# A change to a kernel

A Trainium2 kernel in raw Bass. Each change is traced through the code before it is run; then its result is given, and at the end why.

## The inputs

From the reference program:

~~~python
kernel_name = 'mk_decoder_preln_d2_seqx_r4_ca5b38'
~~~

The reference program's inputs, by name, type and shape:

~~~text
x: float32 [8, 112, 512]
ctx_2048: float32 [8, 375, 512]
mask_Bx1xSxS_fk0: float32 [8, 1, 112, 112]
mask_BxS2_bk0: bool [8, 375]
L0_attn_Wq: float32 [512, 32, 64]
L0_attn_bq: float32 [32, 64]
L0_attn_Wk: float32 [512, 8, 64]
L0_attn_bk: float32 [8, 64]
L0_attn_Wv: float32 [512, 8, 64]
L0_attn_bv: float32 [8, 64]
L0_attn_Wo: float32 [32, 64, 512]
L0_attn_bo: float32 [512]
L0_attn_sinks: float32 [32]
L0_xattn_Wq: float32 [512, 512]
L0_xattn_Wk: float32 [512, 512]
L0_xattn_Wv: float32 [512, 512]
L0_xattn_Wo: float32 [512, 512]
L0_xattn_gate: float32 [1, 32, 1, 1]
L0_ffn_router_logits: float32 [512, 8]
L0_ffn_gating_einsum: float32 [8, 2, 512, 512]
L0_ffn_linear: float32 [8, 512, 512]
L0_ffn_per_expert_scale: float32 [8]
L0_ffn_router_scale: float32 [512]
L1_attn_Wq: float32 [2048, 512]
L1_attn_Wk_down: float32 [64, 512]
L1_attn_Wk_up: float32 [512, 64]
L1_attn_Wv_down: float32 [96, 512]
L1_attn_Wv_up: float32 [512, 96]
L1_attn_k_anchor: float32 [512]
L1_attn_v_anchor: float32 [512]
L1_attn_Wo: float32 [512, 2048]
L1_ffn_amp_w: float32 [512, 512]
L1_ffn_amp_b: float32 [512]
L1_ffn_ph_w: float32 [512, 512]
L1_ffn_ph_b: float32 [512]
L1_ffn_ent_w: float32 [2, 512, 2048]
L1_ffn_ent_b: float32 [2, 2048]
L1_ffn_ent_pw: float32 [2, 2048, 512]
L1_ffn_ent_pb: float32 [2, 512]
L1_ffn_path_w: float32 [2, 2, 512, 512]
L1_ffn_path_b: float32 [2, 2, 512]
L1_ffn_phase: float32 [2, 2, 512]
L1_ffn_ln3_g: float32 [2, 512]
L1_ffn_ln3_b: float32 [2, 512]
L1_ffn_ln4_g: float32 [2, 512]
L1_ffn_ln4_b: float32 [2, 512]
~~~

## The kernel

This version passes the check below. Parts that the changes do not touch are left out, as marked.

~~~python
from contextlib import ExitStack
import numpy as np
import concourse.bass as bass
from concourse import mybir
F32 = mybir.dt.float32
U8 = mybir.dt.uint8
U32 = mybir.dt.uint32
ALU = mybir.AluOpType
ACT = mybir.ActivationFunctionType
AX = mybir.AxisListType
NBATCH = 8
S = 112
D = 512
SC = 375
KC = 125
UB = 2
NU = NBATCH // UB
UT = UB * S
# ... lines 19 to 32 left out
    def up(self, name, key, by=1):
        self.n[name] = self.n.get(name, 0) + by
        assert (name, key) not in self.value, (name, key)
        self.value[name, key] = self.n[name]
        return self.of(name), by
    def landed(self, name, key):
        return self.up(name, key, 16)
    def at(self, name, key):
        return (self.of(name), 0) if self.counting else (self.of(name), self.counted[name, key])
    def again(self):
        self.counted, self.value, self.n, self.counting = self.value, {}, {}, False
class Waits:
    def __init__(self, e):
        self.e, self.seen = e, {}
    def wait_ge(self, sem, value):
        if value > self.seen.get(sem.name, 0):
            self.seen[sem.name] = value
            self.e.wait_ge(sem, value)
class Counted:
    def then_inc(self, *a):
        return self
# ... lines 54 to 60 stand in the diff
    due = 0.0
    for s in main:
        out.append(s)
        spent += cost(s)
        while k < len(fill) and due + cost(fill[k]) * every / 2 <= spent:
            out.append(fill[k])
            due += cost(fill[k]) * every
            k += 1
    return out + fill[k:]
CST = {}
def constants():
    parts = []
    def add(name, a):
        at = sum(p.shape[1] for p in parts)
        CST[name] = (at, a.shape[1])
        parts.append(a.astype(np.float32))
# ... lines 77 to 89 stand in the diff
    c0, s0 = np.cos(ang), np.sin(ang)
    add("q0cos", c0 * f(0.125))
    add("q0sin", s0 * f(0.125))
    add("k0cos", c0)
# ... lines 94 to 100 stand in the diff
    add("kxsin", s1)
    inv = f(1.0) / np.power(f(10000.0), np.arange(0, 128, 2, dtype=f) / f(128))
    ang = (t[:, None] * inv[None, :]).astype(f).T[p % 64]
# ... lines 104 to 106 left out
    spread = np.zeros((128, 512), f)
# ... lines 108 to 115 left out
    add("lower", np.tile((SLOTS * (np.arange(8)[None, :] < np.arange(8)[:, None])).reshape(1, 64), (128, 1)))
    add("first", np.tile(SLOTS * np.arange(8), (128, 1)))
# ... lines 118 to 137 stand in the diff
def rows(st, bs):
    return [("stats", st, b) for b in bs] + [("scale", st, b) for b in bs] + [("turn", st, b) for b in bs]
def norms(st, bs):
    return [("stats", st, b) for b in bs] + [("scale", st, b) for b in bs]
def turns(st, bs):
    return [("turn", st, b) for b in bs]
# ... lines 144 to 151 left out
    at = [(m // 4, m % 4) if 0 <= m < 4 * NU else None for m in (n, n - 1, n - 2)]
# ... lines 153 to 171 left out
        for which in range(2):
# ... lines 173 to 186 left out
def attendx():
    gaps = []
    for n in range(len(TASKS) + 3):
        turns, tail, mine = [], [], shifts(n)
# ... lines 191 to 222 left out
def cross():
    out, gaps = [], attendx()
    for b in range(NBATCH):
        fill = context(b + 1) + [("load", "ct", b + 2)] * (b + 2 < NBATCH) + [("vx", b + 1)] if b + 1 < NBATCH else [("load", "front", j) for j in (1, 2, 0)]
        if b % UB == 0 and b // UB + 1 < NU:
            nxt = projectx(b // UB + 1)
            if b + 5 < NBATCH:
                nxt = norms(1, (b + 4, b + 5)) + nxt + turns(1, (b + 4, b + 5))
            first, nxt = nxt[:len(nxt) // 2], nxt[len(nxt) // 2:]
# ... lines 232 to 257 left out
def experts():
# ... lines 259 to 262 left out
    for j in range(NBLK + 1):
# ... lines 264 to 271 left out
        if j == NBLK - 2:
            out += [("load", "back", 0), ("load", "w1q", 3)]
        if j == NBLK - 1:
# ... lines 275 to 282 stand in the diff
    out = []
    if here:
        out += [("s1", *here), ("c1", *here, 0)]
    if behind:
        out += [("p1", *behind, r) for r in range(2)]
    if here:
        out.append(("c1", *here, 1))
    if last:
        out.append(("w1", *last))
    if behind:
        out += [("v1", *behind, r) for r in range(2)]
    if here:
        out.append(("d1", *here))
    return out
def pace1(step):
# ... lines 298 to 342 left out
def build_order():
# ... lines 344 to 346 left out
    kq, begin = [("kq0", 0, c) for c in range(10)], attend0(0)
# ... lines 348 to 350 left out
    for u in range(NU - 1):
        nxt = project0(u + 1)
        if u + 2 < NU:
            bs = (2 * u + 4, 2 * u + 5)
            if u == 0:
                out += nxt[:4]
                nxt = nxt[4:]
            nxt = norms(0, bs) + nxt[:4] + turns(0, bs) + nxt[4:]
        else:
            nxt = norms(1, (0, 1)) + nxt[:4] + turns(1, (0, 1)) + norms(1, (2, 3)) + nxt[4:] + turns(1, (2, 3))
        out += spread([s for n in range(u == 0, 4) for s in attend0(4 * u + n)], nxt, pace0)
    out += [("load", "wx", n) for n in range(4)] + [("load", "ct", 0)]
# ... lines 363 to 387 stand in the diff
    steps, fill = products(), readout()
    n, m = steps.index(("ent", 1, 14, 0)), fill.index(("v5", NBATCH - 1)) + 1
# ... lines 390 to 418 left out
ANY = (4, 5, 6, 7)
LOW = (4, 5, 6)
ALL = tuple(range(8))
def psum_use(step, late):
    k, a = step[0], step[1:]
    if k == "turn":
        at = {0: ALL if a[1] < 2 else ANY, 1: ANY if a[1] < 2 else LOW, 2: LOW, 3: ANY, 4: (5, 6, 7),
              5: (4 + a[1] % 2,)}[a[0]]
# ... lines 427 to 436 left out
    if k == "p0":
        return ANY, 1, [("odd_out", step)]
    if k in ("v0", "p1", "v1"):
# ... lines 440 to 452 stand in the diff
        return anyx, 1, [(("even_out", "odd_out")[a[1] % 2], step)]
    if k == "xs":
# ... lines 455 to 500 left out
    bank, past = {}, {}
# ... lines 502 to 506 left out
        may, count, events = psum_use(step, late)
# ... lines 508 to 510 left out
        bank[step] = got
# ... lines 512 to 516 left out
RSIZE = 18784
LQS, LOS = [1, 2, 6, 8], [0, 3, 4, 9]
GROUPS = [(3, 7, 8), (0, 1, 2), (4, 6, 9)]
def program(nc, a, out):
    with ExitStack() as ctx:
        def sb(name, shape, dt=F32):
            return ctx.enter_context(nc.sbuf_tensor(name, shape, dt))
        sems = Sems(lambda name: ctx.enter_context(nc.semaphore(name)))
        up, at, landed = sems.up, sems.at, sems.landed
        order = build_order()
        bank_of, past_of = place(order)
        PS = ctx.enter_context(nc.psum_tensor("PS", [128, 8, 512], F32))
        x = sb("x", [128, NBATCH, D])
        xT = sb("xT", [128, 4, NBATCH * S])
        W = sb("W", [128, WSLOTS, 2048])
# ... lines 532 to 538 stand in the diff
        veps = sb("veps", [128, NBATCH])
        mhalf = sb("mhalf", [128, 16])
        xn = sb("xn", [128, 2, D])
        small = sb("small", [128, 2, 5, 32])
# ... lines 543 to 552 left out
        def C(name, lo=0, hi=128):
            at_, n = CST[name]
            return cst[lo:hi, at_:at_ + n]
        def CL(name):
            at_, n = COLS[name]
            return col[:, at_:at_ + n]
        def RW(name, hi=S):
            at_, n = ROWS[name]
            return row[0:hi, at_:at_ + n]
        ident = C("ident")
        place_ = [0]
        def carve(n):
            o = place_[0]
            place_[0] += n
            assert place_[0] <= RSIZE, place_[0]
# ... lines 568 to 573 stand in the diff
            return t.rearrange("p (b n) -> p b n", b=UB)
# ... lines 575 to 596 left out
        RT = carve(9 * UT).rearrange("p (z k n) -> p z k n", z=3, k=3)
# ... lines 598 to 628 left out
        rt = R[:, RSIZE - 9 * D - 24 * 64:RSIZE - 9 * D].rearrange("p (z n) -> p z n", z=24)
# ... lines 630 to 636 left out
        ys_rows = nc.dram_tensor("ys_rows", (NBLK * SLOTS, D), F32, kind="Internal").ap()
# ... lines 638 to 653 stand in the diff
        M5 = carve(2 * 1536).rearrange("p (z t n) -> p z t n", z=2, t=3)
# ... lines 655 to 659 left out
        mu = row[:, 0:8 * SC // 4].bitcast(U8)
# ... lines 661 to 694 left out
        def bcol(c):
            return slice(c * S, (c + 1) * S)
# ... lines 697 to 703 left out
        def x_ready(st_, b):
            u, i = b // UB, b % UB
            if st_ == 0:
# ... lines 707 to 713 stand in the diff
            if k == "kq0" and c < 2:
                bk = CL("bk")
                return K[z][:, c], "k0cos", "k0sin", [bk[:, 2 * c + n:2 * c + n + 1] for n in range(2)], T4a
            if k == "kq0":
                bq, c = CL("bq"), c - 2
                return Q[z][:, c], "q0cos", "q0sin", [bq[:, 2 * c + n:2 * c + n + 1] for n in range(2)], T4a
            if k == "ku":
                bk = CL("kanch")
# ... lines 722 to 728 left out
        lp_slot = {s: n % 4 for n, s in enumerate(lps)}
# ... lines 730 to 732 left out
        rt_slot = {s: n % 3 for n, s in enumerate(rts)}
        rt_past = {s: rts[n - 3] for n, s in enumerate(rts) if n >= 3}
        def out_of(step, which):
            return at(("even_out", "odd_out")[which % 2], step)
        def tensor(e, w):
            def bank(step):
                for ev in past_of[step]:
                    w.wait_ge(*at(*ev))
                return bank_of[step][0]
# ... lines 742 to 759 left out
            def kq0(u, c):
                m = bank(("kq0", u, c))
                tok = rows_of(0, u)
                w.wait_ge(*at("d_w0k", 0) if c < 2 else at(f"d_q{(c - 2) // 2}", "w0q"))
                for ab in range(2):
                    for k in range(4):
                        lo = ((c % 2) * 2 + ab) * 128
# ... lines 767 to 812 left out
            def pj(u, c, which):
                m = bank(("pj", u, c, which))
                tok = rows_of(1, u)
                w.wait_ge(*at(f"d_q{which}", "wx"))
                for k in range(4):
# ... lines 818 to 828 stand in the diff
                w.wait_ge(*at("d_q2", "wx"))
                for k in range(4):
                    o = e.matmul(PS[0:S, m, :], xT[:, k, bcol(b)], Wx[2][:, k, :], start=k == 0, stop=k == 3)
                o.then_inc(*up("proj", ("vx", b)))
            def ck(b, c):
# ... lines 834 to 840 left out
            def cv(b, t):
# ... lines 842 to 848 left out
            def xs(b, c):
# ... lines 850 to 859 left out
            def xc(b, c, par):
# ... lines 861 to 869 left out
            def xt(b, c, par):
# ... lines 871 to 876 left out
            def xct(b, c, par, t_):
# ... lines 878 to 915 left out
            def xw(b):
# ... lines 917 to 922 left out
            def route():
# ... lines 924 to 930 left out
            def rank():
# ... lines 932 to 941 left out
            def bt(j):
# ... lines 943 to 947 left out
            def gu(j):
# ... lines 949 to 957 left out
            def dn(j):
                m = bank(("dn", j))
                w.wait_ge(*at("gate", (j,)))
# ... lines 961 to 965 left out
            def td(u, n):
                m = bank(("td", u, n))
# ... lines 968 to 974 stand in the diff
                w.wait_ge(*at("td", (u, 0)))
                for ab in range(2):
                    lo = (c * 2 + ab) * 128
# ... lines 978 to 986 stand in the diff
                w.wait_ge(*at(f"d_q{c // 2}", "w1q"))
# ... lines 988 to 991 left out
                o.then_inc(*up("proj", ("kq1", u, c)))
            def s1(u, n):
# ... lines 994 to 1004 left out
            def p1(u, n, r):
# ... lines 1006 to 1010 left out
                t.then_inc(*up("p_turned", ("p1", u, n, r)))
            def v1(u, n, r):
                m = bank(("v1", u, n, r))
# ... lines 1014 to 1029 stand in the diff
                w.wait_ge(*at("xT", (4, b)))
                w.wait_ge(*at(f"d_c5t{b % 2}", b))
# ... lines 1032 to 1040 left out
            def v5(b):
# ... lines 1042 to 1072 left out
            def prod(n, l, part, t):
                m = bank(("prod", n, l, part, t))
                w.wait_ge(*at("xT", ("h", n)))
                if part == 0:
                    for n_ in (0, 1) if l else (1,):
                        w.wait_ge(*out_of(("wc", l, 2), n_))
                else:
                    w.wait_ge(*at("path", (l, 2)))
                wk = W[:, (7, 9)[l] if part == 0 else 1 + l, :].rearrange("p (k n) -> p k n", k=4)
                for k in range(4):
# ... lines 1083 to 1090 stand in the diff
                if step[0] in do:
                    do[step[0]](*step[1:])
        def vector(e, w):
# ... lines 1094 to 1106 left out
            def scale(st_, b):
# ... lines 1108 to 1142 left out
                e.tensor_tensor(sm[:, 2, hs], sm[:, 1, hs], RW("sinks")[:, 16 * g + 8 * h:16 * g + 8 * h + 8],
                                ALU.add).then_inc(*up("sink", (u, n, h)))
            def d0(u, n, h):
# ... lines 1146 to 1158 left out
            def v0(u, n, a):
                if a:
                    w.wait_ge(*at("values", ("v0", u, n, a)))
                    e.tensor_copy(OT[:, n % 2, 4:8, :], by4(PS[:, bank_of["v0", u, n, a][0], 0:448])).then_inc(
                        *up("odd_out", ("v0", u, n, a)))
            def add(step, b, before):
                w.wait_ge(*at("attended", step))
                w.wait_ge(*before)
                e.tensor_tensor(x[0:S, b, :], x[0:S, b, :], PS[0:S, bank_of[step][0], :], ALU.add).then_inc(*up("x", step))
            def w0(u, n):
# ... lines 1169 to 1180 stand in the diff
                    e.tensor_copy(KcT[b % 2][:, c, :], PS[:, bank_of["ck", b, c][0], 0:SC]).then_inc(
                        *up("odd_out", ("ck", b, c)))
            def cv(b, t):
                if t % 2:
                    w.wait_ge(*at("context", ("cv", b, t)))
                    w.wait_ge(*at("zeros", f"c{b % 2}"))
                    e.tensor_copy(pairs(Vc[b % 2][0:KC, t, :]), by_pair(PS[0:KC, bank_of["cv", b, t][0], :])).then_inc(
# ... lines 1188 to 1217 left out
            def xt(b, c, par):
# ... lines 1219 to 1222 left out
            def xct(b, c, par, t_):
# ... lines 1224 to 1353 left out
                e.tensor_tensor(r8(11), r8(7), RW("pes").unsqueeze(1).to_broadcast([S, 8, 8]), ALU.mult).then_inc(*own())
# ... lines 1355 to 1360 left out
            def wr():
                w.wait_ge(*at("d_cst", 0))
                for k in range(4):
                    e.tensor_scalar(wr2[:, k, :], CL("wr")[:, 8 * k:8 * k + 8], CL("rscale")[:, k:k + 1], None,
                                    ALU.mult).then_inc(*up("wr2", k))
            def bt(j):
# ... lines 1367 to 1369 left out
                e.tensor_copy(BT[:, j % 2, :, :], by4(PS[:, bank_of["bt", j][0], :])).then_inc(*up("bT", (j,)))
            def gu(j):
# ... lines 1372 to 1375 left out
                e.tensor_tensor(GA[:, j % 2, :, :], by4(GS), by4(PS[:, bank_of["gu", j][1], :]), ALU.mult).then_inc(
                    *up("gate", (j,)))
            def mix(b):
                w.wait_ge(*at("weights", 0))
                for n in range(2):
                    w.wait_ge(*at(f"d_get{b % 4}", (b, 1)))
                    if n:
                        w.wait_ge(*at("half", b))
                    e.scalar_tensor_tensor(x[0:S, b, :], G[0:S, 2 * (b % 4) + n, :], rt[0:S, 23, 8 * n + b:8 * n + b + 1],
# ... lines 1385 to 1392 stand in the diff
                sm = ls[0:S, n % 3]
                v3 = LS[0:S, zz, :].rearrange("p (h n) -> p h n", h=8)
                if piece == 0:
                    w.wait_ge(*at("scores", ("s1", u, n)))
                    e.tensor_tensor(LS[0:S, zz, :].rearrange("p (r j n) -> p r j n", r=2, j=4),
                                    PS[0:S, m:m + 2, 0:448].rearrange("p r (j n) -> p r j n", j=4),
                                    C("causal", 0, S).unsqueeze(1).unsqueeze(1).to_broadcast([S, 2, 4, S]), ALU.add).then_inc(
# ... lines 1400 to 1405 left out
            def d1(u, n):
# ... lines 1407 to 1411 left out
                e.tensor_tensor(v3, v3, sm[:, 2, :].unsqueeze(2).to_broadcast([S, 8, S]), ALU.mult).then_inc(
                    *up("scaled1", (u, n)))
            def p1(u, n, r):
                if r:
                    w.wait_ge(*at("p_turned", ("p1", u, n, r)))
                    e.tensor_copy(LP[0:S, lp_slot["p1", u, n, r], :], PS[0:S, bank_of["p1", u, n, r][0], 0:448]).then_inc(
                        *up("odd_out", ("p1", u, n, r)))
# ... lines 1419 to 1429 stand in the diff
                w.wait_ge(*at("values", ("v1", NU - 2, 3, 1)))
                e.tensor_copy(MF[0:S, :, :], mu[0:S, :].rearrange("p (b n) -> p b n", b=8)).then_inc(*up("ent_sum", "mask"))
                w.wait_ge(*at("ent_sum", "mask"))
# ... lines 1433 to 1489 left out
                e.scalar_tensor_tensor(x[0:S, b, :], PS[0:S, bank_of["v5", b][0], :], s5[0:S, b, 2:3], x[0:S, b, :],
                                       ALU.mult, ALU.add).then_inc(*up("x", ("v5", b)))
# ... lines 1492 to 1555 left out
                e.tensor_scalar(nsink[:, :], row[:, ROWS["sinks"][0]:ROWS["sinks"][0] + 32], -1.0, None, ALU.mult).then_inc(*own())
# ... lines 1557 to 1567 left out
        def scalar(e, w):
# ... lines 1569 to 1615 left out
            def cv(b, t):
# ... lines 1617 to 1624 left out
            def ce(b, c, par, first):
# ... lines 1626 to 1632 left out
            def xt(b, c, par):
# ... lines 1634 to 1637 left out
            def xct(b, c, par, t_):
# ... lines 1639 to 1642 left out
            def xu(b, c):
# ... lines 1644 to 1648 left out
            def xr(b):
# ... lines 1650 to 1654 left out
            def route():
                w.wait_ge(*at("r_shift", 0))
                e.activation(rt[0:S, 6, :], rt[0:S, 6, :], ACT.Exp).then_inc(*up("r_exp", 0))
            def gu(j):
                w.wait_ge(*at("gated", j))
                if j:
                    w.wait_ge(*at("gate", (j - 1,)))
                e.activation(GS, PS[:, bank_of["gu", j][0], :], ACT.Gelu_apprx_tanh).then_inc(*up("gelu", (j,)))
            def dn(j):
                w.wait_ge(*at("expert", j))
                if j >= 2:
# ... lines 1666 to 1674 stand in the diff
                sm = ls[0:S, n % 3]
# ... lines 1676 to 1680 left out
                o.then_inc(*up("exp", ("c1", u, n)))
            def p1(u, n, r):
                if r == 0:
                    w.wait_ge(*at("x", ("mix", NBATCH - 1)))
                    w.wait_ge(*at("p_turned", ("p1", u, n, r)))
                    e.activation(LP[0:S, lp_slot["p1", u, n, r], :], PS[0:S, bank_of["p1", u, n, r][0], 0:448],
                                 ACT.Copy).then_inc(*up("even_out", ("p1", u, n, r)))
# ... lines 1688 to 1695 stand in the diff
                             accum_out=s5[0:S, b, 2:3]).then_inc(*up("exp5", b))
            def t5(b):
                w.wait_ge(*at("p_turned", ("t5", b)))
                e.activation(P5[0:KC, b % 2, :, :].rearrange("p t n -> p (t n)"), PS[0:KC, bank_of["t5", b][0], 0:3 * S],
                             ACT.Copy).then_inc(*up("p5", (b,)))
# ... lines 1701 to 1704 left out
            def wc(l, m):
# ... lines 1706 to 1724 left out
            def wave(t):
# ... lines 1726 to 1729 left out
                if t == 4:
# ... lines 1731 to 1737 stand in the diff
                    do[step[0]](*step[1:])
        def gpsimd(e, w):
# ... lines 1740 to 1744 left out
            def bo(b):
# ... lines 1746 to 1751 stand in the diff
            def d0(u, n, h):
                z, sm = n % 2, small[0:S, n % 2]
                w.wait_ge(*at("recip0", (u, n, h)))
                v = SS[0:S, z, 896 * h:896 * h + 448].rearrange("p (h n) -> p h n", h=4)
                e.tensor_tensor(v, v, sm[:, 4, 8 * h:8 * h + 4].unsqueeze(2).to_broadcast([S, 4, S]), ALU.mult).then_inc(
# ... lines 1757 to 1763 left out
            def rot(u, c, which):
                r = rt_slot[u, c, which]
# ... lines 1766 to 1773 stand in the diff
                    return
                e.tensor_tensor(RT[:, r, 1, :], RT[:, r, 1, :], RT[:, r, 2, :], ALU.add).then_inc(*up("ropex", (u, c, which)))
                w.wait_ge(*at("ropex", (u, c, which)))
                e.tensor_tensor(QM[u % 2][:, c, :, :], RT[:, r, 1, :].unsqueeze(1).to_broadcast([128, 2, UT]),
                                C("parity").unsqueeze(2).to_broadcast([128, 2, UT]), ALU.mult).then_inc(*up("qm", (u, c)))
            def zeros_first():
                w.wait_ge(*at("attended", ("w0", NU - 2, 3)))
                w.wait_ge(*at("rope", ("kq0", NU - 1, 9)))
                e.memset(VX[0], 0.0).then_inc(*up("zeros", "x0"))
            def zeros():
                w.wait_ge(*at("x", ("w0", NU - 1, 3)))
                for z in range(2):
                    e.memset(X1[:, 3072 * z:3072 * z + 3072], 0.0).then_inc(*up("zeros", f"c{z}"))
                e.memset(VX[1], 0.0).then_inc(*up("zeros", "x1"))
            def route():
# ... lines 1789 to 1792 left out
            def put(b):
                w.wait_ge(*at("slot_no", 0))
                w.wait_ge(*at("xn", (2, b)))
                w.wait_ge(*at("d_fill", 0))
                for n in range(2):
                    e.indirect_dma_start(xs_rows, bass.IndirectOffsetOnAxis(slot_no[0:S, 8 * n + b:8 * n + b + 1], 0),
                                         XN2[0:S, b, :], None).then_inc(*landed("d_put", (b, n)))
            def get(b):
# ... lines 1801 to 1808 left out
            def bcomb(l):
                w.wait_ge(*at("d_rows2b", 0))
                w.wait_ge(*at("bc", (l,)))
                e.tensor_tensor(rb(f"entpb{l}"), BC[l], rb(f"entpb{l}"), ALU.add).then_inc(*up("entb", l))
            def wave(t):
# ... lines 1814 to 1816 left out
            def paths(l):
# ... lines 1818 to 1823 left out
            def turnh(n, l, part, t):
# ... lines 1825 to 1831 left out
                w.wait_ge(*at("entb", l) if part == 0 else at("pb", (l, 2)))
                e.tensor_tensor(TS[:, n % 4, :], H[:, t, :], rb(f"entpb{l}" if part == 0 else f"pb{l}0"), ALU.add).then_inc(
                    *up("biased", n))
            def xf(t):
# ... lines 1836 to 1842 stand in the diff
                    power(step[1:], step[2])
                elif step[0] in ("kq0", "ku", "kq1"):
# ... lines 1845 to 1853 left out
        def sync(e, w):
            def put(name, key, *pairs):
                for n, (d, s) in enumerate(pairs):
                    e.dma_start(d, s).then_inc(*landed(name, key if n == len(pairs) - 1 else (key, n)))
# ... lines 1858 to 1864 left out
            def load(what, *k):
                n = k[-1]
                if what == "x":
                    put(f"d_x{n}", 0, (x[0:S, n * UB:(n + 1) * UB, :], a["x"][:, n * UB:(n + 1) * UB, :]))
# ... lines 1869 to 1875 stand in the diff
                elif what == "w0q":
                    put(f"d_q{n}", "w0q", (W[:, n:n + 1, :], a["w0q"][:, n:n + 1, :]))
                elif what == "w0o":
                    put("d_w0o", 0, (W[:, 6:10, :], a["w0o"]))
                elif what == "wx":
                    w.wait_ge(*at("proj", ("kq0", NU - 1, 9)))
                    put(f"d_q{n}", "wx", (W[:, n:n + 1, :], a["wx"][:, n:n + 1, :]))
                elif what == "ct":
                    w.wait_ge(*at("context", ("cv", n - 1, 2)) if n else at("proj", ("kq0", NU - 1, 9)))
                    put("d_ct", n, (CT, a["ctxT"][n]))
# ... lines 1886 to 1893 stand in the diff
                    wt, pw = ent_at(0, n % 3)
                    if n == 1:
                        w.wait_ge(*at("context", ("cv", 7, 2)))
                        w.wait_ge(*at("proj", ("vx", 7)))
                        w.wait_ge(*at("values", ("xcv", 6, 3, 1, 2)))
                    if n == 3:
                        w.wait_ge(*at("attended", ("xw", 7)))
# ... lines 1901 to 1934 left out
                elif what == "w1q":
                    w.wait_ge(*(at("upped", NBLK - 2), at("expert", NBLK - 2), at("upped", NBLK - 1), at("expert", NBLK - 3))[n])
                    if n in (1, 2):
                        w.wait_ge(*at("d_get1", (1, 1)) if n == 1 else at("d_get3", (3, 1)))
                    put(f"d_q{n}", "w1q", (W[:, LQS[n]:LQS[n] + 1, :], a["w1q"][:, n:n + 1, :]))
                elif what == "w1s":
# ... lines 1941 to 1947 stand in the diff
                        w.wait_ge(*at("product", (0, 15)))
                        w.wait_ge(*at("ent_sum", (0, 15)))
                    put("d_w1o", n, (W[:, LOS[n]:LOS[n] + 1, :], a["w1o"][:, n:n + 1, :]))
                elif what == "ent":
                    l, j = k
                    wt, pw = ent_at(l, j)
                    w.wait_ge(*at("proj", ("kq1", NU - 1, 7)))
# ... lines 1955 to 2012 left out
def kmaj(w):
    k, n = w.shape
    return w.reshape(k // 128, 128, n).transpose(1, 0, 2)
def slots(w):
    return np.ascontiguousarray(w.reshape(128, -1, 2048))
def layout(i):
# ... lines 2019 to 2036 left out
    ku = i["L1_attn_Wk_up"].reshape(2, 2, 2, 64, 64).transpose(4, 0, 2, 1, 3).reshape(64, 512)
    small = np.zeros((128, 1664), np.float32)
# ... lines 2039 to 2045 stand in the diff
    o["entwT"] = np.stack([kmaj(w.T).reshape(128, 4, 2048) for w in i["L1_ffn_ent_w"]])
    o["entpw"] = np.stack([kmaj(w).reshape(128, 4, 2048) for w in i["L1_ffn_ent_pw"]])
# ... lines 2048 to 2055 left out
    cols = [
        i["L0_attn_bq"].reshape(2, 4, 4, 32, 2).transpose(1, 3, 0, 2, 4).reshape(128, 16),
        i["L0_attn_bk"].reshape(2, 4, 32, 2).transpose(1, 2, 0, 3).reshape(128, 4),
# ... lines 2059 to 2068 stand in the diff
    import concourse.bacc as bacc
    from concourse.bass_utils import run_bass_kernel_spmd as run
# ... lines 2071 to 2078 left out
~~~

## The check

Each version is built for the chip and then run in the instruction-level simulator with its race detector on. The run must end, and the outputs must be finite and agree with the reference within bounds. A version can fail by a data race, a semaphore race, a deadlock, NaN or inf, wrong values, a read of memory that it has not written, or a refusal by the build. The simulator fills memory that was never written with NaN and refuses most reads of bytes that still belong to an earlier tile.

## Change 1, to the kernel above

~~~diff
--- before.py
+++ after.py
@@ -54,7 +54,7 @@
     def wait_ge(self, *a, **k):
         return self
     indirect_dma_start = matmul = transpose = activation = tensor_tensor = tensor_scalar = scalar_tensor_tensor = wait_ge
-    tensor_reduce = tensor_copy = bn_stats = bn_aggr = reciprocal = memset = dma_start = wait_ge
+    stream_shuffle = tensor_reduce = tensor_copy = bn_stats = bn_aggr = reciprocal = memset = dma_start = wait_ge
 def spread(main, fill, cost):
     out, spent, k = [], 0.0, 0
     every = sum(cost(s) for s in main) / max(1e-9, sum(cost(s) for s in fill)) if fill else 0.0
@@ -77,13 +77,6 @@
     f = np.float32
     p = np.arange(128)
     add("ident", np.eye(128))
-    rot = np.zeros((128, 128), f)
-    for j in range(128):
-        if j % 16 < 8:
-            rot[j + 8, j] = -1.0
-        else:
-            rot[j - 8, j] = 1.0
-    add("rot", rot)
     t = np.arange(S, dtype=f)
     inv = f(1.0) / np.power(f(150000.0), np.arange(32, dtype=f) * f(2.0) / f(64))
     ang = (t[:, None] * inv[None, :]).astype(f).T[p % 32]
@@ -94,7 +87,7 @@
     add("k0sin", s0)
     inv = f(1.0) / f(10000.0) ** (np.arange(0, 16, 2, dtype=f) / f(16))
     ang = np.outer(t, inv).astype(f).T[p % 8]
-    c1, s1 = np.cos(ang), np.sin(ang)
+    c1, s1 = np.cos(ang), np.where(p % 16 < 8, -1.0, 1.0).astype(f)[:, None] * np.sin(ang)
     add("qxcos", c1 * f(0.25))
     add("qxsin", s1 * f(0.25))
     add("kxcos", c1)
@@ -118,20 +111,21 @@
     add("block", np.tile(SLOTS * (np.arange(FIRST, NBLK) - 1), (128, 1)))
     add("halfpi", np.full((128, 1), np.pi / 2))
     return np.ascontiguousarray(np.concatenate(parts, 1))
+HALVES = [j + 8 if j % 16 < 8 else j - 8 for j in range(32)]
 CONSTS = constants()
 NCST = CONSTS.shape[1]
-COLS = {"bq": (0, 16), "bk": (16, 4), "rscale": (20, 4), "kanch": (24, 4), "wr": (28, 32), "entb": (60, 32)}
-NCOL = 92
-ROWS = {"bv": (0, 512), "bo": (512, 512), "sinks": (1024, 32), "gate": (1056, 32), "pes": (1088, 8),
-        "vanch": (1096, 512)}
-NROW = 1608
+COLS = {"bq": (0, 16), "bk": (16, 4), "rscale": (20, 4), "kanch": (24, 4), "wr": (28, 32), "entb": (60, 32),
+        "vanch": (92, 4)}
+NCOL = 96
+ROWS = {"bv": (0, 512), "bo": (512, 512), "sinks": (1024, 32), "gate": (1056, 32), "pes": (1088, 8)}
+NROW = 1096
 ROW2 = ["ampb", "phb", "ph00", "ph01", "ph10", "ph11", "entpb0", "entpb1", "pb00", "pb01", "pb10", "pb11",
         "g30", "b30", "g31", "b31", "g40", "b40", "g41", "b41"]
 WSLOTS = 10
 COST = {"turn": 0.45, "kq0": 1.6, "vp0": 1.75, "s0": 1.3, "p0": 0.42, "v0": 0.8, "w0": 6.9,
-        "pj": 1.55, "rt": 0.4, "vx": 1.75, "ck": 2.55, "cv": 3.5, "xs": 0.45, "xc": 0.65, "xt": 0.42, "xct": 0.45,
+        "pj": 1.55, "vx": 1.75, "ck": 2.55, "cv": 3.5, "xs": 0.45, "xc": 0.65, "xt": 0.42, "xct": 0.45,
         "xv": 0.25, "xcv": 0.25, "xr": 0.2, "xb": 1.8, "xw": 3.5,
-        "td": 1.5, "ku": 0.8, "vp1": 0.9, "s1": 2.6, "p1": 0.42, "v1": 0.8, "w1": 6.9,
+        "td": 0.75, "ku": 0.8, "vp1": 0.65, "kq1": 3.0, "s1": 2.6, "p1": 0.42, "v1": 0.8, "w1": 6.9,
         "r5": 2.6, "t5": 0.4, "v5": 2.6, "ent": 1.75, "eb": 0.9}
 def cost(step):
     return COST.get(step[0], 0.0)
@@ -275,8 +269,10 @@
             out += [("ea", 0, k) for k in range(FRONT, 16)]
     return out + part(range(FRONT, 16)) + [("get", 0), ("get", 1)]
 def project1(u):
-    return [("td", u, 0), ("td", u, 1), ("ku", u, 0), ("ku", u, 1)] + [("vp1", u, i) for i in range(UB)] + [
+    return [("td", u, 0)] + [("vp1", u, i) for i in range(UB)] + [("ku", u, 0), ("ku", u, 1)] + [
         ("kq1", u, c) for c in range(8)]
+def absorb():
+    return [("ba",)] + [("wp", kv, j) for kv in range(4) for j in range(3)] + [("bb",)]
 def attend1(n):
     at = [(m // 4, m % 4) if 0 <= m < 4 * NU else None for m in (n, n - 1, n - 2)]
     here, behind, last = at
@@ -363,25 +359,32 @@
     out += attend0(4 * NU - 4)
     out += spread([s for n in range(4 * NU - 3, 4 * NU + 2) for s in attend0(n)],
                   projectx(0) + [("zeros", 0), ("vx", 0)] + [("ck", 0, c) for c in range(4)], pace0)
-    out += [("load", "mask", 0), ("load", "vanch", 0)] + [("cv", 0, t) for t in range(3)] + [("load", "ct", 1)]
+    out += [("load", "mask", 0)] + [("cv", 0, t) for t in range(3)] + [("load", "ct", 1)]
     out += cross() + [("scale", 2, 6), ("turn", 2, 6)]
     out += experts()
     out += [("load", "w1q", 1), ("mix", 0), ("stats", 3, 0), ("mix", 1), ("stats", 3, 1), ("scale", 3, 0), ("scale", 3, 1), ("get", 2), ("get", 3)]
-    out += [("load", "w1q", 2), ("wc", 0, 0), ("wc", 0, 2), ("get", 4), ("get", 5)] + turns(3, (0, 1)) + project1(0)[:6]
-    kq = project1(0)[6:]
+    out += [("load", "w1q", 2)] + [("load", "w1o", n) for n in range(4)] + [("wc", 0, 0), ("wc", 0, 2), ("get", 4), ("get", 5)] + turns(3, (0, 1)) + project1(0)[:5]
+    kq = project1(0)[5:]
     out += kq[:1] + [("mix", 2), ("get", 6)] + kq[1:2] + [("mix", 3), ("get", 7)] + norms(3, (2, 3)) + kq[2:3] + [("mix", 4)]
     out += kq[3:4] + [("mix", 5)] + kq[4:5] + turns(3, (2, 3)) + [("mix", 6)]
-    begin = attend1(0)
-    out += [("mix", 7)] + begin[:-1] + kq[5:7] + begin[-1:] + kq[7:] + [("load", "w1o", n) for n in (2, 3, 0, 1)] + [("load", "mu", 0)]
+    begin, once = attend1(0), absorb()
+    out += [("mix", 7)] + once[:4] + begin[:-1] + kq[5:7] + begin[-1:] + kq[7:] + [("load", "mu", 0)]
     for u in range(NU):
         nxt = project1(u + 1) if u + 1 < NU else []
         if u + 2 < NU:
             bs = (2 * u + 4, 2 * u + 5)
-            nxt = norms(3, bs) + nxt[:6] + turns(3, bs) + nxt[6:]
+            nxt = norms(3, bs) + nxt[:5] + turns(3, bs) + nxt[5:]
+        for b in (2 * u + 2, 2 * u + 3) if u + 1 < NU else ():
+            nxt.append(("bo1", b))
         if u == NU - 1:
             out += [("load", "c5t", 0), ("load", "ent", 1, 1), ("load", "c5t", 1), ("load", "ent", 1, 2)]
             nxt = norms(4, (0, 1)) + turns(4, (0,))
-        out += spread([s for n in range(u == 0, 4) for s in attend1(4 * u + n)], nxt, pace1)
+        if u == 0:
+            second = attend1(1)
+            out += once[4:10] + second + once[10:]
+        if u == 2:
+            out += [("bo1", 0), ("bo1", 1)]
+        out += spread([s for n in range(2 * (u == 0), 4) for s in attend1(4 * u + n)], nxt, pace1)
     out += [("load", "c5", 0), ("load", "c5", 1), ("mu",)]
     out += attend1(4 * NU) + attend1(4 * NU + 1)
     out += [("load", "ent", 1, 0), ("load", "ent", 1, 3), ("load", "rows2a", 0)]
@@ -440,13 +443,17 @@
         return ANY, 1, [(("even_out", "odd_out")[a[2] % 2], step)]
     if k in ("w0", "w1"):
         return ANY, 1, [("x", step)]
+    if k == "wp":
+        return ANY, 1, [("td", ("wp", *a))]
+    if k == "ba":
+        return ANY, 1, [("bc", "parts")]
+    if k == "bb":
+        return ANY, 1, [("bc", "row")]
     if k == "td":
         return ANY, 1, [("td", a)]
     anyx = LOW if late else ANY
     if k == "pj":
         return anyx, 1, [("pj", a)]
-    if k == "rt":
-        return anyx, 1, [("rsin", a)]
     if k == "vx":
         return anyx, 1, [("vx", a)]
     if k in ("ck", "cv"):
@@ -532,7 +539,7 @@
         R = sb("R", [128, RSIZE])
         cst = sb("cst", [128, NCST])
         col = sb("col", [128, NCOL])
-        row = sb("row", [128, NROW])
+        row = sb("row", [128, 1608])
         st = sb("st", [128, NBATCH, 6])
         mv = sb("mv", [128, NBATCH, 2])
         rstd = sb("rstd", [128, NBATCH])
@@ -568,6 +575,8 @@
             return R[:, o:o + n]
         def by4(t):
             return t.rearrange("p (c n) -> p c n", c=4)
+        def by3(t):
+            return t.rearrange("p (c n) -> p c n", c=3)
         def over(t, n):
             return t.unsqueeze(1).to_broadcast([128, n, S])
         def two(t):
@@ -638,16 +647,18 @@
         place_[0] = 0
         LQ = carve(2 * 16 * UT).rearrange("p (z c a n) -> p z c a n", z=2, c=8, a=2)
         LK = carve(2 * 4 * UT).rearrange("p (z c a n) -> p z c a n", z=2, c=2, a=2)
-        LV = carve(2 * UB * 512).rearrange("p (z b n) -> p z b n", z=2, b=UB)
+        LV = carve(2 * UB * 96).rearrange("p (z b n) -> p z b n", z=2, b=UB)
+        BACC, BROW = carve(512), carve(512)
+        carve(640)
         LT = carve(2 * UT).rearrange("p (k n) -> p k n", k=2)
         T4b = carve(4 * UT).rearrange("p (k n) -> p k n", k=4)
         LS = carve(2 * 896).rearrange("p (z n) -> p z n", z=2)
         LP = carve(4 * 448).rearrange("p (z n) -> p z n", z=4)
-        LOT = carve(2 * 8 * S).rearrange("p (z t n) -> p z t n", z=2, t=8)
+        LOT = carve(2 * 6 * S).rearrange("p (z t n) -> p z t n", z=2, t=6)
         Wlq = [W[:, n, :].rearrange("p (c k n) -> p c k n", c=2, k=4) for n in LQS]
         Wlo = [W[:, n, :].rearrange("p (t n) -> p t n", n=D) for n in LOS]
         down_w = [W[:, 5, 0:256].rearrange("p (k n) -> p k n", k=4), W[:, 5, 256:640].rearrange("p (k n) -> p k n", k=4)]
-        ku_w, vu_w = W[0:64, 5, 640:1152], W[0:96, 5, 1152:1664]
+        ku_w, vu_w = W[0:64, 5, 640:1152], W[:, 5, 1152:1536].rearrange("p (g n) -> p g n", g=4)
         scale1 = float(np.float32(1.0) / np.sqrt(np.float32(128)))
         place_[0] = 0
         C5 = carve(2 * 1500).rearrange("p (z k n) -> p z k n", z=2, k=4)
@@ -707,7 +718,7 @@
                 return at(f"d_x{u}", 0)
             return {1: lambda: at("x", ("w0", u, 2 * i + 1)), 2: lambda: at("x", ("xw", b)),
                     3: lambda: at("x", ("mix", b)), 4: lambda: at("x", ("w1", u, 2 * i + 1)),
-                    5: lambda: at("x", ("v5", b))}[st_]()
+                    5: lambda: at("x", ("v5", b))}[st_]() if st_ != 4 or u else at("bo", ("o", b))
         def rope_of(step):
             k, u, c = step
             z = u % 2
@@ -818,11 +829,6 @@
                     o = e.matmul(PS[:, m, 0:UT], Wx[which][:, k, c * 128:(c + 1) * 128], xT[:, k, tok], start=k == 0,
                                  stop=k == 3)
                 o.then_inc(*up("proj", ("pj", u, c, which)))
-            def rot(u, c, which):
-                m = bank(("rt", u, c, which))
-                w.wait_ge(*at("pj", (u, c, which)))
-                e.matmul(PS[:, m, 0:UT], C("rot"), RT[:, rt_slot[u, c, which], 0, :], start=True, stop=True).then_inc(
-                    *up("proj", ("rt", u, c, which)))
             def vx(b):
                 m = bank(("vx", b))
                 w.wait_ge(*at("xT", (1, b)))
@@ -968,7 +974,7 @@
                 tok = rows_of(3, u)
                 w.wait_ge(*at("d_w1s", 0))
                 for k in range(4):
-                    o = e.matmul(PS[0:(64, 96)[n], m, 0:UT], down_w[n][:, k, :], xT[:, k, tok], start=k == 0, stop=k == 3)
+                    o = e.matmul(PS[0:64, m, 0:UT], down_w[n][:, k, :], xT[:, k, tok], start=k == 0, stop=k == 3)
                 o.then_inc(*up("proj", ("td", u, n)))
             def ku(u, c):
                 m = bank(("ku", u, c))
@@ -978,9 +984,33 @@
                     o = e.matmul(PS[:, m, ab * UT:(ab + 1) * UT], ku_w[:, lo:lo + 128], LT[0:64, 0, :], start=True, stop=True)
                 o.then_inc(*up("proj", ("ku", u, c)))
             def vp1(u, i):
-                m = bank(("vp1", u, i))
-                w.wait_ge(*at("td", (u, 1)))
-                e.matmul(PS[0:S, m, :], LT[0:96, 1, bcol(i)], vu_w, start=True, stop=True).then_inc(*up("proj", ("vp1", u, i)))
+                m, b = bank(("vp1", u, i)), u * UB + i
+                w.wait_ge(*at("xT", (3, b)))
+                w.wait_ge(*at("d_w1s", 0))
+                for k in range(4):
+                    o = e.matmul(PS[0:S, m, 0:96], xT[:, k, bcol(b)], down_w[1][:, k, :], start=k == 0, stop=k == 3)
+                o.then_inc(*up("proj", ("vp1", u, i)))
+            def wp(kv, j):
+                m = bank(("wp", kv, j))
+                w.wait_ge(*at("d_w1s", 0))
+                for q in range(4):
+                    lo = 32 * (q if q < 3 else j)
+                    o = e.matmul(PS[32 * q:32 * q + 32, m, :], vu_w[:, kv, lo:lo + 32], Wlo[kv][:, j if q < 3 else 3, :],
+                                 start=True, stop=True)
+                o.then_inc(*up("proj", ("wp", kv, j)))
+            def ba():
+                m = bank(("ba",))
+                w.wait_ge(*at("d_w1o", 3))
+                for kv in range(4):
+                    for q in range(4):
+                        o = e.matmul(PS[32 * q:32 * q + 32, m, :], CL("vanch")[:, kv:kv + 1].to_broadcast([128, 32]),
+                                     Wlo[kv][:, q, :], start=kv == 0, stop=kv == 3)
+                o.then_inc(*up("proj", ("ba",)))
+            def bb():
+                m = bank(("bb",))
+                w.wait_ge(*at("bc", "parts"))
+                e.matmul(PS[:, m, :], C("one").to_broadcast([128, 128]), BACC, start=True, stop=True).then_inc(
+                    *up("proj", ("bb",)))
             def kq1(u, c):
                 m = bank(("kq1", u, c))
                 tok = rows_of(3, u)
@@ -1014,16 +1044,19 @@
                 i, g, z = n // 2, n % 2, u % 2
                 w.wait_ge(*out_of(("p1", u, n, r), r))
                 w.wait_ge(*at("vproj", ("vp1", u, i)))
-                kv = 2 * g + r
-                e.matmul(PS[:, m, 0:448], LV[0:S, z, i, kv * 128:(kv + 1) * 128], LP[0:S, lp_slot["p1", u, n, r], :], start=True,
-                         stop=True).then_inc(*up("values", ("v1", u, n, r)))
+                for j in range(3):
+                    for q in range(4):
+                        lo, h = (32 * q, j) if q < 3 else (32 * j, 3)
+                        o = e.matmul(PS[32 * q:32 * q + 32, m, bcol(j)], LV[0:S, z, i, lo:lo + 32],
+                                     LP[0:S, lp_slot["p1", u, n, r], bcol(h)], start=True, stop=True)
+                o.then_inc(*up("values", ("v1", u, n, r)))
             def w1(u, n):
                 m, g = bank(("w1", u, n)), n % 2
-                w.wait_ge(*at("d_w1o", 1))
                 for r in range(2):
+                    w.wait_ge(*at("td", ("wp", 2 * g + r, 2)))
                     w.wait_ge(*out_of(("v1", u, n, r), r))
-                for c in range(8):
-                    o = e.matmul(PS[0:S, m, :], LOT[:, n % 2, c, :], Wlo[2 * g + c // 4][:, c % 4, :], start=c == 0, stop=c == 7)
+                for c in range(6):
+                    o = e.matmul(PS[0:S, m, :], LOT[:, n % 2, c, :], Wlo[2 * g + c // 3][:, c % 3, :], start=c == 0, stop=c == 5)
                 o.then_inc(*up("attended", ("w1", u, n)))
             def r5(b):
                 m = bank(("r5", b))
@@ -1083,8 +1116,8 @@
                     o = e.matmul(PS[:, m, :], xT[:, k, tcol(t)], wk[:, k, :], start=k == 0, stop=k == 3)
                 o.then_inc(*up("mixed", n))
             do = {"turn": turn, "turnh": turnh, "kq0": kq0, "vp0": vp0, "s0": s0, "p0": p0, "v0": v0, "w0": w0,
-                  "pj": pj, "rt": rot, "vx": vx, "ck": ck, "cv": cv, "xs": xs, "xc": xc, "xt": xt, "xct": xct, "xv": xv,
-                  "xcv": xcv, "xr": xr, "xb": xb, "xw": xw, "route": route, "rank": rank, "bt": bt, "gu": gu, "dn": dn, "td": td, "ku": ku, "vp1": vp1,
+                  "pj": pj, "vx": vx, "ck": ck, "cv": cv, "xs": xs, "xc": xc, "xt": xt, "xct": xct, "xv": xv,
+                  "xcv": xcv, "xr": xr, "xb": xb, "xw": xw, "route": route, "rank": rank, "bt": bt, "gu": gu, "dn": dn, "td": td, "ku": ku, "vp1": vp1, "wp": wp, "ba": ba, "bb": bb,
                   "kq1": kq1, "s1": s1, "p1": p1, "v1": v1, "w1": w1, "r5": r5, "t5": t5, "v5": v5, "ent": ent,
                   "eb": eb, "amp": amp, "prod": prod}
             for step in order:
@@ -1169,12 +1202,9 @@
                 b = u * UB + n // 2
                 add(("w0", u, n), b, at("x", ("w0", u, n - 1)) if n % 2 else at("bo", b))
             def rot(u, c, which):
-                r, m = rt_slot[u, c, which], bank_of["rt", u, c, which][0]
-                w.wait_ge(*at("proj", ("rt", u, c, which)))
-                if (u, c, which) in rt_past:
-                    w.wait_ge(*at("ropex", rt_past[u, c, which]))
-                e.tensor_tensor(two(RT[:, r, 2, :]), two(PS[:, m, 0:UT]), over(C(("qxsin", "kxsin")[which]), UB),
-                                ALU.mult).then_inc(*up("rsin", (u, c, which)))
+                r = rt_slot[u, c, which]
+                w.wait_ge(*at("pj", (u, c, which)))
+                e.stream_shuffle(RT[:, r, 2, :], RT[:, r, 0, :], HALVES).then_inc(*up("halves", (u, c, which)))
             def ck(b, c):
                 if c % 2:
                     w.wait_ge(*at("context", ("ck", b, c)))
@@ -1385,8 +1415,7 @@
                                            x[0:S, b, :], ALU.mult, ALU.add).then_inc(*up(*(("x", ("mix", b)) if n else ("half", b))))
             def vp1(u, i):
                 w.wait_ge(*at("proj", ("vp1", u, i)))
-                w.wait_ge(*at("d_vanch", 0))
-                e.tensor_tensor(LV[0:S, u % 2, i, :], PS[0:S, bank_of["vp1", u, i][0], :], RW("vanch"), ALU.add).then_inc(
+                e.tensor_copy(LV[0:S, u % 2, i, :], PS[0:S, bank_of["vp1", u, i][0], 0:96]).then_inc(
                     *up("vproj", ("vp1", u, i)))
             def c1(u, n, piece):
                 m, zz = bank_of["s1", u, n][0], n % 2
@@ -1419,11 +1448,11 @@
             def v1(u, n, r):
                 if r:
                     w.wait_ge(*at("values", ("v1", u, n, r)))
-                    e.tensor_copy(LOT[:, n % 2, 4:8, :], by4(PS[:, bank_of["v1", u, n, r][0], 0:448])).then_inc(
+                    e.tensor_copy(LOT[:, n % 2, 3:6, :], by3(PS[:, bank_of["v1", u, n, r][0], 0:336])).then_inc(
                         *up("odd_out", ("v1", u, n, r)))
             def w1(u, n):
                 b = u * UB + n // 2
-                add(("w1", u, n), b, at("x", ("w1", u, n - 1) if n % 2 else ("mix", b)))
+                add(("w1", u, n), b, at("x", ("w1", u, n - 1)) if n % 2 else at("bo", ("o", b)) if u else at("x", ("mix", b)))
             def mask5():
                 w.wait_ge(*at("d_mu", 0))
                 w.wait_ge(*at("scores", ("s1", NU - 1, 3)))
@@ -1666,9 +1695,8 @@
                     w.wait_ge(*at(f"d_y{j % 2}", j - 2))
                 e.activation(Y[:, j % 2, :], PS[:, bank_of["dn", j][0], :], ACT.Copy).then_inc(*up("y_out", (j,)))
             def td(u, n):
-                m = (64, 96)[n]
                 w.wait_ge(*at("proj", ("td", u, n)))
-                e.activation(LT[0:m, n, :], PS[0:m, bank_of["td", u, n][0], 0:UT], ACT.Copy).then_inc(*up("td", (u, n)))
+                e.activation(LT[0:64, n, :], PS[0:64, bank_of["td", u, n][0], 0:UT], ACT.Copy).then_inc(*up("td", (u, n)))
             def c1(u, n, piece):
                 if piece == 0:
                     return
@@ -1688,8 +1716,17 @@
             def v1(u, n, r):
                 if r == 0:
                     w.wait_ge(*at("values", ("v1", u, n, r)))
-                    e.activation(LOT[:, n % 2, 0:4, :], by4(PS[:, bank_of["v1", u, n, r][0], 0:448]), ACT.Copy).then_inc(
+                    e.activation(LOT[:, n % 2, 0:3, :], by3(PS[:, bank_of["v1", u, n, r][0], 0:336]), ACT.Copy).then_inc(
                         *up("even_out", ("v1", u, n, r)))
+            def wp(kv, j):
+                w.wait_ge(*at("proj", ("wp", kv, j)))
+                e.activation(Wlo[kv][:, j, :], PS[:, bank_of["wp", kv, j][0], :], ACT.Copy).then_inc(*up("td", ("wp", kv, j)))
+            def ba():
+                w.wait_ge(*at("proj", ("ba",)))
+                e.activation(BACC, PS[:, bank_of["ba",][0], :], ACT.Copy, scale=1 / 32).then_inc(*up("bc", "parts"))
+            def bb():
+                w.wait_ge(*at("proj", ("bb",)))
+                e.activation(BROW, PS[:, bank_of["bb",][0], :], ACT.Copy).then_inc(*up("bc", "row"))
             def r5(b):
                 w.wait_ge(*at("shift5", b))
                 e.activation(S5[0:S, b % 2, :], S5[0:S, b % 2, :], ACT.Exp, bias=s5[0:S, b, 1:2], scale=scale5,
@@ -1731,7 +1768,7 @@
                     w.wait_ge(*at("amped", (NT - 1, 1)))
                 sines(H[:, t, :], s_, c_, float(np.pi), ("w", t))
             do = {"first": first, "turn": turn, "turnh": turnh, "m0": m0, "v0": v0, "pj": pj, "vx": vx, "ck": ck, "cv": cv, "xe": xe,
-                  "ce": ce, "xt": xt, "xct": xct, "xu": xu, "xr": xr, "route": route, "gu": gu, "dn": dn, "td": td, "c1": c1, "p1": p1,
+                  "ce": ce, "xt": xt, "xct": xct, "xu": xu, "xr": xr, "route": route, "gu": gu, "dn": dn, "td": td, "c1": c1, "p1": p1, "wp": wp, "ba": ba, "bb": bb,
                   "v1": v1, "r5": r5, "t5": t5, "pc": pc, "wc": wc, "eb": eb, "sine": sine, "bound": bound, "wave": wave}
             for step in order:
                 if step[0] in do:
@@ -1746,6 +1783,13 @@
                 w.wait_ge(*at("xn", (0, b)))
                 w.wait_ge(*at("d_row", 0))
                 e.tensor_tensor(x[0:S, b, :], x[0:S, b, :], RW("bo"), ALU.add).then_inc(*up("bo", b))
+            def bo1(b):
+                w.wait_ge(*at("bc", "row"))
+                if b >= UB:
+                    w.wait_ge(*at("xn", (3, b)))
+                else:
+                    w.wait_ge(*at("x", ("w1", 0, 2 * b + 1)))
+                e.tensor_tensor(x[0:S, b, :], x[0:S, b, :], BROW[0:S, :], ALU.add).then_inc(*up("bo", ("o", b)))
             def scale(st_, b):
                 if st_ == 0 and b >= 2 * UB:
                     bo(b)
@@ -1766,8 +1810,11 @@
                 w.wait_ge(*at("pj", (u, c, which)))
                 e.tensor_tensor(two(RT[:, r, 1, :]), two(RT[:, r, 0, :]), over(C(("qxcos", "kxcos")[which]), UB),
                                 ALU.mult).then_inc(*up("rcos", (u, c, which)))
+                w.wait_ge(*at("halves", (u, c, which)))
+                e.tensor_tensor(two(RT[:, r, 2, :]), two(RT[:, r, 2, :]), over(C(("qxsin", "kxsin")[which]), UB),
+                                ALU.mult).then_inc(*up("rsin", (u, c, which)))
+                w.wait_ge(*at("rcos", (u, c, which)))
                 w.wait_ge(*at("rsin", (u, c, which)))
-                w.wait_ge(*at("rcos", (u, c, which)))
                 if which:
                     e.tensor_tensor(KX[u % 2][:, c, :], RT[:, r, 1, :], RT[:, r, 2, :], ALU.add).then_inc(
                         *up("ropex", (u, c, which)))
@@ -1836,7 +1883,7 @@
                 w.wait_ge(*at("d_xf", NT - 1))
                 e.tensor_tensor(amp_at(t), amp_at(t), rb("b41"), ALU.add).then_inc(*up("x_beta", t))
             e.memset(mhalf[:, :], -0.5).then_inc(*up("mhalf", 0))
-            do = {"bo": bo, "scale": scale, "d0": d0, "rt": rot, "route": route, "put": put, "get": get, "bcomb": bcomb, "wave": wave, "paths": paths,
+            do = {"bo": bo, "bo1": bo1, "scale": scale, "d0": d0, "rt": rot, "route": route, "put": put, "get": get, "bcomb": bcomb, "wave": wave, "paths": paths,
                   "turnh": turnh, "xf": xf}
             for step in order:
                 if step[0] == "stats":
@@ -1869,7 +1916,7 @@
                 elif what == "cst":
                     put("d_cst", 0, (cst[:, :], a["consts"]), (col[:, :], a["cols"]))
                 elif what == "row":
-                    put("d_row", 0, (row[:, 0:1096], a["rows"][:, 0:1096]))
+                    put("d_row", 0, (row[:, 0:1096], a["rows"]))
                 elif what in ("w0k", "w0v"):
                     z = int(what == "w0v")
                     put("d_" + what, 0, (W[:, 4 + z, :], a["w0kv"][:, z, :]))
@@ -1886,8 +1933,6 @@
                 elif what == "mask":
                     w.wait_ge(*at("x", ("w0", NU - 1, 3)))
                     put("d_mask", 0, (MK[0:S], a["mask"]))
-                elif what == "vanch":
-                    put("d_vanch", 0, (row[:, 1096:1608], a["rows"][:, 1096:1608]))
                 elif what == "fill":
                     put("d_fill", 0, *((xs_rows[896 * z:896 * z + 896, :], a["x"].rearrange("p b n -> (p b) n")) for z in range(3)))
                 elif what == "front":
@@ -1941,7 +1986,6 @@
                     w.wait_ge(*at("attended", ("xw", 7)))
                     put("d_w1s", 0, (W[:, 5, 0:1664], a["w1s"]))
                 elif what == "w1o":
-                    w.wait_ge(*at("d_get3", (7, 1)))
                     if n >= 2:
                         w.wait_ge(*at("upped" if n == 2 else "expert", NBLK - 1))
                     else:
@@ -2039,7 +2083,7 @@
     small[:, 0:256] = kmaj(i["L1_attn_Wk_down"].T).reshape(128, 256)
     small[:, 256:640] = kmaj(i["L1_attn_Wv_down"].T).reshape(128, 384)
     small[0:64, 640:1152] = ku
-    small[0:96, 1152:1664] = i["L1_attn_Wv_up"].T
+    small[:, 1152:1536] = kmaj(i["L1_attn_Wv_up"]).reshape(128, 384)
     o["w1s"] = small
     o["ctx"] = i["ctx_2048"].reshape(8, 3, KC, D).transpose(0, 2, 1, 3)
     o["cmask"] = np.broadcast_to(i["mask_BxS2_bk0"].reshape(1, 8 * SC), (S, 8 * SC))
@@ -2059,10 +2103,11 @@
         i["L0_ffn_router_scale"].reshape(4, 128).T,
         i["L1_attn_k_anchor"].reshape(2, 2, 2, 64).transpose(1, 3, 0, 2).reshape(128, 4),
         kmaj(i["L0_ffn_router_logits"]).reshape(128, 32),
-        i["L1_ffn_ent_b"].reshape(2, 16, 128).transpose(2, 0, 1).reshape(128, 32)]
+        i["L1_ffn_ent_b"].reshape(2, 16, 128).transpose(2, 0, 1).reshape(128, 32),
+        i["L1_attn_v_anchor"].reshape(4, 128).T]
     o["cols"] = np.concatenate(cols, 1)
     rows = [i["L0_attn_bv"].ravel(), i["L0_attn_bo"], i["L0_attn_sinks"], i["L0_xattn_gate"].ravel(),
-            i["L0_ffn_per_expert_scale"], i["L1_attn_v_anchor"]]
+            i["L0_ffn_per_expert_scale"]]
     o["rows"] = np.broadcast_to(np.concatenate(rows), (128, NROW))
     return {k: np.ascontiguousarray(v) for k, v in o.items()}
 def kernel(**inputs):
~~~

### Trace

1. Hunks in order.
- `Counted` gains `stream_shuffle`. Constant `rot` goes; `qxsin`/`kxsin` take a sign. `HALVES` is new.
- `vanch` moves from `ROWS` to `COLS` (NCOL 96, NROW 1096); `row` stays 1608 wide.
- `project1` becomes 13 steps: one `td`, two `vp1`, two `ku`, eight `kq1`. `absorb` adds `ba`, 12 `wp`, `bb`. `build_order` loads w1o earlier and adds `bo1`.
- `psum_use`: `wp`, `ba`, `bb` added, `rt` removed.
- Carve: LV shrinks to 384; BACC, BROW and a 640 pad follow; LOT becomes 6 blocks. `vu_w` is [128,4,96].
- PE: `rot` removed; `wp`, `ba`, `bb` new; `vp1`, `v1`, `w1` rewritten.
- Vector: the shuffle; `vp1` copies 96 columns. Scalar: `wp`, `ba`, `bb`. Pool: `bo1` and the sine product.
- Sync: `vanch` load removed; w1o loses its `d_get3` wait. The layouts change to match.

2. Does the shuffle equal the old rotation? Old: output j<8 (mod 16) is -x[j+8], otherwise x[j-8]. `HALVES` swaps 8 with 8 inside each 32, and the sign -1 for p%16<8 moves into `s1`. Equal.

3. RT ordering. Vector now waits only `pj` before writing RT[r,2]. The previous reader of that slot is Pool's `ropex` add. Scalar's `pj` body, which must not overwrite RT[r,0] before its readers finish, is left out. Pool waits `halves` before its product and `rsin` and `rcos` before the add; within the step the chain closes.

4. Widths. Rows: 512+512+32+32+8=1096. Cols: 92+4=96, `vanch` last in both lists. The `d_row` DMA writes row[:,0:1096]; nothing printed reads beyond it.

5. Is the absorbed product right? `wp(kv,j)`: quadrants q=0,1,2 hold rank block q of head j; q=3 holds rank block j of head 3. `v1` places head j, block q and head 3, block j alike. `w1` sums 6 chunks, LOT[c] against Wlo[2g+c//3][:,c%3]. First trip c=0 is kv 2g, chunk 0; last c=5 is kv 2g+1, chunk 2. `kmaj(Wv_up)` gives [p,kv,96]. The algebra holds.

6. In-place write of Wlo. Scalar overwrites Wlo[kv][:,j] after `proj` of `wp(kv,j)`. Later `wp` reads slot j+1 and slot 3, neither yet overwritten. `ba` reads all four earlier on PE, and MATMULs complete in program order. `w1` waits `td` of ("wp",kv,2). w1o loads run 0..3, so key 3 is 64, the full total. Closed.

7. PSUM in `ba`. Four accumulation groups are open in one bank, each in its own 32-partition quadrant. The Trainium skill's PSUM page says that `first_mm` clears bank × written quadrants, so they are independent. BACC is scaled by 1/32; the ones matmul sums 4×32 rows back. No sink is printed for layer 1, so the anchor row is a constant addend.

8. w1o without `d_get3`. Slots 4 and 9 belong to the last group (4,6,9): `upped` and `expert` of NBLK-1 free them. Slots 0 and 3 wait `product (0,15)` and `ent_sum (0,15)`. G is not in W by the printed indices. No hole.

9. `bo1` and x. For b≥2 it follows `xn (3,b)`, and `w1(u, even)` waits `bo ("o",b)`. For b=0,1 it follows w1(0,2b+1), and `x_ready(4,b)` with u=0 returns the `bo` event. `bb` precedes every `bo1` in order. No cycle.

10. Order of `wp` and `w1`: once[:4] is `ba` and kv 0; once[4:10] is kv 1 and 2; kv 3 and `bb` follow attend1(1). w1(0,0) comes in attend1(2), w1(0,1) in attend1(3). Both are later than their weights.

11. Carve offsets. LQ 0..7168, LK 7168..8960. Old LV 8960..11008: z=0 at 8960..9984, (z=1,i=0) 9984..10496, (z=1,i=1) 10496..11008. New LV: z=0 8960..9152, (z=1,i=0) 9152..9248, (z=1,i=1) 9248..9344; BACC 9344..9856, BROW 9856..10368. LT starts at 11008 in both, so later offsets hold and LOT only shrinks. The live u=3 values have thus moved down.

12. Who overwrites those bytes? `mask5` writes MF, 8·375=3000 columns, on Vector after `scores (s1,NU-1,3)` and `values (v1,NU-2,3,1)`. The second wait releases LV z=0, which indicates that MF reaches past 8960. The step `("mu",)` stands before attend1(16), so v1(3,3) is still to come; v1(3,2) also follows s1(3,3) on PE. Both read LV[z=1,i=1].

13. Where does MF end? C5 takes 0..3000 and M5 3000..6072. The next carves are left out. S5 (2·375) and P5 (2·336), if carved before MF, put it at 7494..10494. That ends just under old (z=1,i=1) at 10496, and old (z=1,i=0) is released because v1(3,1) precedes s1(3,3) on PE. With the new layout it covers 9248..9344. If only S5 or only P5 precedes, it ends at 9822 or 9744 and still covers them. Only MF directly after M5, ending at 9072, misses.

14. BROW under MF: bo1(7) reads it on Pool in the u=2 section; the later rstd work for stage 4 on Pool, in stats order, probably puts Vector behind it. This is the lesser risk.

15. Weighing. Algebra, PSUM and weight slots close. The open place is LV z=1, moved under a mask write whose waits name only u=2's values. The exact MF offset is unseen, so this is a likelihood and not a certainty: the forecast is a data race between the `MF` tensor_copy and the last `v1` reads of LV. Should MF lie lower, the version passes.

Verdict before the run: it fails with a data race (chance of passing: 47 in 100).

### Result

The version passed the check. It also gave the right result on a Trainium2 chip.

## Why change 1 passed

A near version failed with a semaphore race:

~~~text
SemaphoreRace: PE (I-7387) waits for semaphore $147 d_w1o >= 16, which can be met by SP (I-498) (incremented it to 16) and also by SP (I-502) (incremented it to 64): on hardware the wait may pass after either.
~~~

From that version to this one:

~~~diff
--- before.py
+++ after.py
@@ -994,5 +994,4 @@
                 m = bank(("wp", kv, j))
                 w.wait_ge(*at("d_w1s", 0))
-                w.wait_ge(*at("d_w1o", kv))
                 for q in range(4):
                     lo = 32 * (q if q < 3 else j)
@@ -1002,6 +1001,6 @@
             def ba():
                 m = bank(("ba",))
+                w.wait_ge(*at("d_w1o", 3))
                 for kv in range(4):
-                    w.wait_ge(*at("d_w1o", kv))
                     for q in range(4):
                         o = e.matmul(PS[32 * q:32 * q + 32, m, :], CL("vanch")[:, kv:kv + 1].to_broadcast([128, 32]),
~~~

The place where the near version broke was `d_w1o`. Four weight loads, `n` = 0 to 3, each add 16 to this one semaphore, for totals of 16, 32, 48 and 64. `ba` now has a single wait, `w.wait_ge(*at("d_w1o", 3))`, for 64, which fewer than all four loads cannot reach. `once[:4]` puts `ba` before every `wp` on PE, so `wp` needs no wait of its own on `d_w1o`.

The near version waited `at("d_w1o", kv)`, that is 16 for `kv` = 0. The message says that PE (I-7387) waits for `d_w1o >= 16`, which SP (I-498), reaching 16, or SP (I-502), reaching 64, can meet. I-7387 is likely the `kv` = 0 wait in `ba`, which precedes `wp`; the message names the engine, the semaphore and the value, but not the line.

The rule comes from the message and from the Trainium skill's DMA page: with several DMAs in flight on one semaphore, early engine completions of a later load can fill the count of an earlier one. In the kernel before the change, `w1` waited for key 1, the last load in the order (2, 3, 0, 1), so it also waited for the full total.

The trace in hindsight. Steps 12, 13 and 15 carried the forecast. Step 13 tried placements of `MF` ("if carved before MF") although its offset is not printed, and step 15 called the overlap "a likelihood". The detector found no race there, so the simulated layout likely keeps `MF` clear of the late `LV` reads. Step 13 itself listed a safe placement, ending at 9072, which reaches `LV` z=0 and agrees with the printed wait on `("v1", NU - 2, 3, 1)`. The printed code showed no fault, and the verdict should have rested on that.

The arithmetic of step 11 recounts correctly: 384+512+512+640 = 2048, the old `LV` size. Step 14's "probably" rests on a Vector wait whose lines are left out; the passing run reports no race on `BROW`. Step 8's "G is not in W" is also unsupported, since G's allocation is not shown.

Step 6 closed the real risk rightly with "key 3 is 64, the full total", but did not ask what a smaller count would allow.

To carry over. When several DMAs in flight increment one semaphore and a consumer is moved or split, check that each wait is for the total of all of them, or that every increment it does not count is ordered after the wait or after the increments it counts, because otherwise a smaller count can be met by a later load.
